# A change to a kernel

A Trainium2 kernel in raw Bass. Each change is traced through the code before it is run; then its result is given, and at the end why.

## The inputs

From the reference program:

~~~python
kernel_name = 'mk_adj_preln_d4_adj_r2_af1c97'
~~~

The reference program's inputs, by name, type and shape:

~~~text
x: float32 [1354, 256]
adj: float32 [1354, 1354]
L0_gnn_weight: float32 [256, 256]
L0_gnn_learnable_diag_1: float32 [256]
L0_gnn_bias: float32 [256]
L1_gnn_W_sa: float32 [256, 256]
L1_gnn_a_sa: float32 [1, 512]
L1_gnn_W_gcnb: float32 [256, 256]
L1_gnn_b_gcnb: float32 [256]
L1_gnn_Wa: float32 [1, 512]
L1_gnn_ba: float32 [1]
L1_gnn_Wb: float32 [1, 512]
L1_gnn_bb: float32 [1]
L2_gnn_W_stack: float32 [2, 256, 512]
L3_gnn_W1: float32 [256, 64]
L3_gnn_W2: float32 [64, 64]
L3_gnn_W3: float32 [256, 64]
L3_gnn_U1: float32 [2, 256, 256]
L3_gnn_U2: float32 [2, 256, 256]
L3_gnn_U3: float32 [2, 256, 256]
L3_gnn_gamma: float32 [256]
L3_gnn_beta: float32 [256]
~~~

## The kernel

This version passes the check below. Parts that the changes do not touch are left out, as marked.

~~~python
from contextlib import ExitStack
import concourse.bass as bass
from concourse import mybir
F32 = mybir.dt.float32
F32R = mybir.dt.float32r
U32 = mybir.dt.uint32
ALU = mybir.AluOpType
ACT = mybir.ActivationFunctionType
AX = mybir.AxisListType
P = 128
N = 1354
NT = -(-N // P)
NP = NT * P
# ... lines 14 to 18 left out
SLOPE = 0.01
P_NUC = 0.9
RT = 4
# ... lines 22 to 25 left out
COARSE_BITS = {"A0": 5, "A1": 8}
ACT_TILES = 4
DVE_TILES = NT - ACT_TILES
PJ = {name: NT * k for k, name in enumerate(["L0", "L1", "L2a", "L2b", "L3s", "L3q", "L3a"])}
GA = {name: NT * k for k, name in enumerate(["L0", "L1b", "L1a", "L2a", "L2b", "L3s", "L3t", "A0", "A1"])}
SCO = {name: NT * k for k, name in enumerate(["L2a", "L2b", "A0", "A1"])}
MSK = {name: NT * k for k, name in enumerate(["L1a", "L2a", "L2b"])}
KEEP = {name: NT * k for k, name in enumerate(["A0", "A1"])}
WPREP = {name: k + 1 for k, name in enumerate(["L0", "L1", "L1r", "L2a", "L2b", "L3s", "L3u", "L3q", "L3a"])}
NORM = {name: k + 1 for k, name in enumerate(["L0", "L1", "L2", "L3", "end"])}
def wait(eng, sem, value):
    if isinstance(value, int) and value <= 0:
        return
    eng.wait_ge(sem, value)
def pipeline(eng, *steps, peel=3, first=0, ring=2):
    def turn(t, place, static):
        for lag, step in steps:
            if static and not 0 <= t - lag < NT:
                continue
            step(t - lag, (place - lag) % ring)
    for t in range(first, peel):
        turn(t, t % ring, True)
    if peel < NT:
        assert (NT - peel) % ring == 0
        with eng.Fori(peel, NT - ring + 1, ring) as t:
            for k in range(ring):
# ... lines 52 to 57 stand in the diff
def build(nc, x, adjT, w0, d0, b0, w_sa, a_sa, w_gc, b_gc, wa, ba, wb, bb, w_l2, w1, w2, w3, u1, u2, u3, gamma,
          beta, out):
    with ExitStack() as ctx:
        def sb(name, shape, dt=F32, at=ctx):
            return at.enter_context(nc.sbuf_tensor(name, shape, dt))
        def sem(name):
            return ctx.enter_context(nc.semaphore(name))
# ... lines 65 to 67 left out
        FH = sb("feat_hi", [P, NT, D + 2], F32R)
# ... lines 69 to 71 left out
        TMP = sb("tmp", [P, NP])
# ... lines 73 to 79 left out
        stats = sb("stats", [P, NT, 6])
        mv = sb("mean_var", [P, NT, 2])
        var = sb("var_eps", [P, NT])
        std = sb("std", [P, NT])
        rstd = sb("rstd", [P, NT])
        nmr = sb("neg_mean_rstd", [P, NT])
        small = sb("small", [P, 36, NT])
        nmax, zsum, rz, rowsum, rrow, colsum, rcol = (small[:, k, :] for k in range(7))
        cut, mass, bits, cand, keep, zkept, rkept, target = (small[:, 7 + k, :] for k in range(8))
        den, rden, ra, rowsc, colsc = (small[:, 15 + k, :] for k in range(5))
        nudged, relu_sum, sign_sum, upper, below, above, strict, ties, qlim, short, over, acc, open_, tied, bad = (
            small[:, 20 + k, :] for k in range(15))
        top8 = sb("top8", [P, 3, NT, 8])
        flags = sb("flags", [P, 3])
        real = sb("real_row", [P, 1])
        flag_i = sb("flag_int", [1, 3], U32)
        vab = sb("vab", [P, NT, 3])
        tab = sb("tab", [P, NT, 2])
        bab = sb("bab", [P, 2])
        d1 = sb("d1", [P, KB])
        hT_H = SH[:, 0, 0:KB * RT, :].rearrange("p (k r) i -> p k r i", k=KB)
        hT_L = SL[:, 0, 0:KB * RT, :].rearrange("p (k r) i -> p k r i", k=KB)
        rows_in = TMP[:, 0:RT * D].rearrange("p (r d) -> p r d", r=RT)
        raw = TMP[:, 0:KB * 520].rearrange("p (k n) -> p k n", k=KB)
        strip = TMP[:, :].rearrange("p (j i) -> p j i", j=NT)
        expt = [Y[:, :, :].rearrange("p t d -> p (t d)")[:, b * NP:(b + 1) * NP] for b in range(2)]
        l1_strip = [*expt, TMP[:, :]]
        with ExitStack() as scope:
            AT = sb("adj_t", [P, NT, NP], F32, scope)
            with ExitStack() as s1:
                F2H = sb("feat2_hi", [P, NT, D + 2], F32R, s1)
                F2L = sb("feat2_lo", [P, NT, D + 2], F32R, s1)
                SLB = sb("s_left", [P, NP], F32, s1)
# ... lines 113 to 119 left out
            with ExitStack() as s2:
                TH = sb("whs_t_hi", [P, 4, NP], F32R, s2)
                TL = sb("whs_t_lo", [P, 4, NP], F32R, s2)
# ... lines 123 to 131 left out
        with ExitStack() as scope:
            E = sb("e_rows", [P, NT, N], F32, scope)
            with ExitStack() as s4:
                TQH = sb("qk_t_hi", [P, 2, NP], F32R, s4)
                TQL = sb("qk_t_lo", [P, 2, NP], F32R, s4)
            with ExitStack() as s5:
                EQ = sb("is_tie", [P, NT, N], mybir.dt.uint8, s5)
            hold = sb("qk_hold", [P, 4 * NP], F32, scope)
            AQH = sb("aq_hi", [P, 2, P], F32R, scope)
            AQL = sb("aq_lo", [P, 2, P], F32R, scope)
            VQH = sb("wqk_hi", [P, KB, D], F32R, scope)
            VQL = sb("wqk_lo", [P, KB, D], F32R, scope)
            UA = sb("u_rows_a", [P, NT, D], F32, scope)
            ET2 = sb("kept_tile", [P, NP], F32, scope)
            gam = sb("gamma_bcast", [P, D], F32, scope)
            bet = sb("beta_bcast", [P, D], F32, scope)
# ... lines 148 to 150 left out
        OUT = [ctx.enter_context(nc.psum_tensor(f"out{b}", [P, BANK], F32)) for b in range(2)]
        pbank = [[SC[:, 0:BANK], SC[:, BANK:2 * BANK], SC[:, 2 * BANK:]],
                 [OUT[0][:, :], OUT[1][:, :], TP[:, 2 * BANK:]]]
        TPS = TP[:, 0:NP].rearrange("p (j i) -> p j i", j=NT)
        ld_x, ld_adj, ld_small, ld_l1, ld_w, ld_late, stored = (sem(n) for n in (
            "ld_x", "ld_adj", "ld_small", "ld_l1", "ld_w", "ld_late", "stored"))
        consts = sem("consts")
        d_made = sem("d_made")
        raw_ready = sem("raw_ready")
        w_hi, w_lo = sem("w_hi"), sem("w_lo")
        w12_t, w12_c, w12_m, w12_d = (sem(n) for n in ("w12_t", "w12_c", "w12_m", "w12_d"))
        var_ready, std_ready, norm_ready = sem("var_ready"), sem("std_ready"), sem("norm_ready")
        h_rows = sem("h_made")
        staged = sem("rows_staged")
        turned = sem("rows_turned")
        turn_hi, turn_lo = sem("turn_hi"), sem("turn_lo")
        projected = sem("projected")
        proj_hi, proj_read = sem("proj_hi"), sem("proj_read")
        strip_hi, strip_lo = sem("strip_hi"), sem("strip_lo")
        gathered, gather_read = sem("gathered"), sem("gather_read")
        q_staged, scored, maxed, exped = (sem(n) for n in ("q_staged", "scored", "maxed", "exped"))
        strip_turned, masked, kept = sem("strip_turned"), sem("masked"), sem("kept")
        z_summed, scored_z, e_raw = sem("z_summed"), sem("lrelu_made"), sem("e_raw")
        gate_in, gate_out = sem("gate_in"), sem("gate_out")
        sig_out, x_l1 = sem("sig_out"), sem("x_l1")
        adj_plus = sem("adj_plus")
        cand_ready, act_mass, act_step = sem("cand_ready"), sem("act_mass"), sem("act_step")
        flag_ready, flag_sum = sem("flag_ready"), sem("flag_sum")
        general = {name: sem(f"general_{name}") for name in KEEP}
        tie_step = {name: sem(f"tie_step_{name}") for name in KEEP}
        second_look = {name: sem(f"second_look_{name}") for name in KEEP}
        raised = sem("raised")
        pads = sem("pads")
        col_sums = sem("col_sums")
        dve_done = sem("dve_done")
        fin, x_beta = sem("final_rows"), sem("x_plus_beta")
        dve_lead, dve_mid, dve_tail, dve_seq = (sem(n) for n in ("dve_lead", "dve_mid", "dve_tail", "dve_seq"))
        fin_a = sem("final_scaled")
# ... lines 189 to 191 left out
        def jrows(tile):
            return tile[:, 0:NP].rearrange("p (j i) -> p j i", j=NT)
        def turned_bank(b):
            return TP[:, BANK * b:BANK * b + D].rearrange("p (k i) -> p k i", k=KB)
        def turned_width(t, r):
            if r % 2:
                return t * P - P, 2 * P
            if isinstance(t, int) and t == NT - 1:
# ... lines 200 to 205 left out
        def cols(t):
            return bass.ds(t * P, P)
        @block.sync
        def _(sp):
# ... lines 210 to 219 left out
            sp.wait_ge(turned, PJ["L0"] + NT)
# ... lines 221 to 231 left out
            sp.wait_ge(strip_lo, GA["L2a"] + NT)
            sp.wait_ge(strip_hi, GA["L2a"] + NT)
            sp.dma_start(raw[:, :, 0:2 * D], w_rows(w_l2[1])).then_inc(ld_w, 16)
            sp.wait_ge(strip_lo, GA["L2b"] + NT)
            sp.wait_ge(strip_hi, GA["L2b"] + NT)
            sp.dma_start(raw[:, :, 0:D], w_rows(u1[0])).then_inc(ld_w, 16)
            sp.dma_start(raw[:, :, D:2 * D], w_rows(u2[0])).then_inc(ld_w, 16)
            sp.wait_ge(w_hi, WPREP["L3s"])
            sp.wait_ge(w_lo, WPREP["L3s"])
# ... lines 241 to 246 left out
            sp.wait_ge(strip_turned, SCO["A0"] + NT)
# ... lines 248 to 258 left out
        for name, count in (("L0", 1), ("L1", 6), ("L1r", 2), ("L2a", 1), ("L2b", 1), ("L3s", 2), ("L3u", 2),
# ... lines 260 to 263 left out
        def _(pool):
# ... lines 265 to 272 left out
            def lo_of_tmp(g0, src):
                def step(t, b):
                    wait(pool, strip_hi, g0 + t + 1)
                    wait(pool, gathered, g0 + t - 1)
                    pool.tensor_tensor(SL[:, b, :, :], jrows(src[t % 3 if len(src) == 3 else b]), SH[:, b, :, :].bitcast(F32),
                                       ALU.subtract).then_inc(strip_lo, 1)
                return step
            def stage_q(s0, kb, src_hi, src_lo, dst_hi, dst_lo):
                def step(t, b):
                    wait(pool, scored, s0 + t - 1)
                    pool.tensor_copy(dst_hi(b), src_hi[:, 0:kb, cols(t)])
                    pool.tensor_copy(dst_lo(b), src_lo[:, 0:kb, cols(t)]).then_inc(q_staged, 1)
                return step
            def q_l2(s0):
                return stage_q(s0, KB, TH, TL, lambda b: QH[:, b, :, :], lambda b: QL[:, b, :, :])
            def q_a(s0):
                return stage_q(s0, 1, TQH, TQL, lambda b: AQH[:, b:b + 1, :], lambda b: AQL[:, b:b + 1, :])
            pool.wait_ge(projected, PJ["L1"] + NT)
            def sum_z(t, b):
                wait(pool, strip_hi, GA["L1a"] + t - 2)
                wait(pool, strip_lo, GA["L1a"] + t - 2)
                if t == 2:
                    pool.wait_ge(w_hi, WPREP["L2a"])
                    pool.wait_ge(w_lo, WPREP["L2a"])
                pool.tensor_tensor(
                    jrows(l1_strip[t % 3]), SLB[:, cols(t)].rearrange("p (a i) -> p a i", a=1).broadcast_to([P, NT, P]),
                    vab[:, :, 2:3].broadcast_to([P, NT, P]), ALU.add).then_inc(z_summed, 1)
            pool.wait_ge(proj_read, PJ["L1"] + NT)
            pool.wait_ge(proj_hi, PJ["L1"] + NT)
            pipeline(pool, (0, sum_z), (2, lo_of_tmp(GA["L1a"], l1_strip)), peel=NT)
            for name in ("L2a", "L2b"):
                pool.wait_ge(proj_read, PJ[name] + NT)
                pool.wait_ge(proj_hi, PJ[name] + NT)
                pipeline(pool, (0, q_l2(SCO[name])), (2, lo_of_tmp(GA[name], [TMP, TMP])))
            pool.wait_ge(masked, MSK["L2b"] + NT)
# ... lines 308 to 310 left out
            for name, pj in (("A0", "L3q"), ("A1", "L3a")):
                pool.wait_ge(proj_read, PJ[pj] + NT)
                pool.wait_ge(proj_hi, PJ[pj] + NT)
                pipeline(pool, (0, q_a(SCO[name])))
# ... lines 315 to 319 left out
        def _(act):
            def split_w(name, dst, src):
                act.wait_ge(raw_ready, WPREP[name])
# ... lines 323 to 327 left out
            def stage_norm(p0):
                def step(t, r):
                    wait(act, turned, p0 + t - 3)
                    act.activation(rows_in[:, r:r + 1, :], X[:, bass.ds(t, 1), :], ACT.Relu,
                                   bias=nmr[:, bass.ds(t, 1)], scale=rstd[:, bass.ds(t, 1)]).then_inc(staged, 1)
                return step
            def stage_copy(p0, src):
                def step(t, r):
                    wait(act, turned, p0 + t - 3)
                    act.activation(rows_in[:, r:r + 1, :], src[:, bass.ds(t, 1), :], ACT.Copy).then_inc(staged, 1)
                return step
            def turn(p0):
                def step(t, r):
                    wait(act, turned, p0 + t + 1)
                    wait(act, projected, p0 + t - 2 - r % 2)
                    act.activation(hT_H[:, :, r, :], turned_bank(r % 2), ACT.Copy).then_inc(turn_hi, 1)
                return step
            def evac(p0, *parts):
                def step(t, r):
                    wait(act, projected, p0 + t + 1)
                    ins = None
                    for part in parts:
                        done = part(t, r)
                        ins = ins if done is None else done
# ... lines 352 to 358 stand in the diff
                        ins = act.activation(dst(c, n)[:, which, :], src, ACT.Copy)
                    return ins if turned_products(t, r, banks) else None
                return part
            def copy_part(dst, bank, c0, n, scale=None):
                def part(t, r):
                    b = r % 2
                    if scale is None:
                        return act.activation(dst(t), pbank[b][bank][:, c0:c0 + n], ACT.Copy)
                    return act.activation(dst(t), pbank[b][bank][:, c0:c0 + n], ACT.Copy,
                                          scale=scale[:, bass.ds(t, 1)])
                return part
            def hi_of_adj(g0):
                def step(t, b):
                    wait(act, gathered, g0 + t - 1)
                    act.activation(SH[:, b, :, :], AT[:, :, cols(t)], ACT.Copy).then_inc(strip_hi, 1)
                return step
            def hi_of_tmp(g0, m0, src):
                def step(t, b):
                    wait(act, masked, m0 + t + 1)
                    wait(act, gathered, g0 + t - 1)
                    act.activation(SH[:, b, :, :], jrows(src[t % 3 if len(src) == 3 else b]), ACT.Copy).then_inc(strip_hi, 1)
                return step
            def exp_l2(s0):
                def step(t, b):
                    wait(act, maxed, s0 + t + 1)
                    wait(act, strip_turned, s0 + t - 1)
                    act.activation(expt[b][:, 0:N], SC[:, 0:N], ACT.Exp, bias=nmax[:, bass.ds(t, 1)],
                                   accum_out=zsum[:, bass.ds(t, 1)]).then_inc(exped, 1)
                return step
            fh = lambda n: (lambda t: FH[:, t, 0:n] if isinstance(t, int) else FH[:, bass.ds(t, 1), 0:n])
            split_w("L0", WH[:, :, 0:2 * D], raw[:, :, 0:2 * D])
            act.wait_ge(ld_x, 16)
            root("L0")
            act.wait_ge(w_lo, WPREP["L0"])
            project_rows(PJ["L0"], stage_norm(PJ["L0"]), copy_part(lambda t: FH[:, bass.ds(t, 1), 0:D], 0, D, D))
            act.wait_ge(projected, PJ["L0"] + NT)
            act.wait_ge(ld_adj, 16 * NT)
            for t in range(2):
                hi_of_adj(GA["L0"])(t, t)
# ... lines 398 to 400 left out
            pipeline(act, (0, hi_of_adj(GA["L0"])), first=2)
            act.wait_ge(gathered, GA["L0"] + NT)
            root("L1")
            act.wait_ge(w_lo, WPREP["L1r"])
            project_rows(
                PJ["L1"], stage_norm(PJ["L1"]), copy_part(lambda t: FH[:, bass.ds(t, 1), 0:D + 2], 0, 0, D + 2),
                copy_part(lambda t: F2H[:, bass.ds(t, 1), 0:D], 1, 0, D),
# ... lines 408 to 420 stand in the diff
            root("L2")
            act.wait_ge(x_l1, 1)
            def norm_h(t, r=0):
                act.activation(H[:, bass.ds(t, 1), :], X[:, bass.ds(t, 1), :], ACT.Relu, bias=nmr[:, bass.ds(t, 1)],
                               scale=rstd[:, bass.ds(t, 1)]).then_inc(h_rows, 1)
            for name in ("L2a", "L2b"):
                if name == "L2b":
                    split_w("L2b", WH[:, :, 0:2 * D], raw[:, :, 0:2 * D])
                    act.wait_ge(gather_read, GA["L2a"] + NT)
                act.wait_ge(w_lo, WPREP[name])
                act.wait_ge(gathered, GA[name])
                project_rows(
                    PJ[name], stage_norm(PJ[name]) if name == "L2a" else stage_copy(PJ[name], H), copy_part(lambda t: FH[:, bass.ds(t, 1), 0:D], 0, 0, D),
                    turned_part(lambda c, n: TH[:, :, bass.ds(c, n)], 2),
                    before=[(1, norm_h)] if name == "L2a" else [])
                act.wait_ge(pads, 1)
                act.wait_ge(projected, PJ[name] + NT)
                pipeline(act, (0, exp_l2(SCO[name])), (1, hi_of_tmp(GA[name], MSK[name], [TMP, TMP])))
            act.wait_ge(gathered, GA["L2b"] + NT)
            act.wait_ge(adj_plus, 1)
            for t in range(2):
                hi_of_adj(GA["L3s"])(t, t)
            root("L3")
            each_tile(act, norm_h)
            pipeline(act, (0, hi_of_adj(GA["L3s"])), first=2)
            split_w("L3s", WH[:, :, 0:2 * D], raw[:, :, 0:2 * D])
            split_w("L3u", VH[:, :, :], raw[:, :, 0:2 * D])
            act.wait_ge(gather_read, GA["L3s"] + NT)
            act.wait_ge(gate_in, 2)
            act.wait_ge(w_lo, WPREP["L3u"])
            project_rows(
                PJ["L3s"], stage_copy(PJ["L3s"], UG), copy_part(lambda t: FH[:, bass.ds(t, 1), 0:D], 1, 0, D, rrow),
                copy_part(lambda t: G2H[:, bass.ds(t, 1), :], 1, D, D, rcol))
            act.wait_ge(projected, PJ["L3s"] + NT)
            pipeline(act, (0, hi_of_adj(GA["L3t"])))
            split_w("L3q", VQH[:, :, :], raw[:, :, 0:D])
            act.wait_ge(gather_read, GA["L3t"] + NT)
            act.wait_ge(w_lo, WPREP["L3q"])
            project_rows(
                PJ["L3q"], stage_copy(PJ["L3q"], H), lambda t, r: act.activation(FH[:, bass.ds(t, 1), 0:D], H[:, bass.ds(t, 1), :], ACT.Copy),
                turned_part(lambda c, n: TQH[:, :, bass.ds(c, n)], 1))
            def exp_a(s0):
                def step(t, b):
                    wait(act, maxed, s0 + t + 1)
                    act.activation(E[:, bass.ds(t, 1), :], [SC, TP][b][:, 0:N], ACT.Exp, bias=nmax[:, bass.ds(t, 1)],
                                   accum_out=zsum[:, bass.ds(t, 1)]).then_inc(exped, 1)
                return step
            def coarse(name):
                out2 = UA[:, :, :].rearrange("p t d -> p (t d)")
                before = COARSE_BITS["A0"] if name == "A1" else 0
                with act.Fori(0, COARSE_BITS[name], 1) as i:
                    act.wait_ge(cand_ready, i + (before + 1))
                    for k in range(2 * ACT_TILES):
                        t = DVE_TILES + k // 2
                        if k >= 2:
                            act.wait_ge(act_step, i * (2 * ACT_TILES) + (before * 2 * ACT_TILES + k - 1))
                        act.activation(out2[:, (k % 2) * N:(k % 2 + 1) * N], E[:, t, :],
                                       [ACT.Relu, ACT.Sign][k % 2], bias=nudged[:, t:t + 1],
                                       accum_out=[relu_sum, sign_sum][k % 2][:, t:t + 1]).then_inc(act_step, 1)
            def hi_of_turned(g0, s0):
                def step(t, b):
                    wait(act, strip_turned, s0 + t + 1)
                    wait(act, gathered, g0 + t - 1)
                    act.activation(SH[:, b, :, :], TPS, ACT.Copy).then_inc(strip_hi, 1)
# ... lines 485 to 491 left out
            act.wait_ge(w_lo, WPREP["L3a"])
# ... lines 493 to 502 left out
            def last(t):
                act.activation(Y[:, bass.ds(t, 1), :], Y[:, bass.ds(t, 1), :], ACT.Identity,
                               bias=nmr[:, bass.ds(t, 1)], scale=rstd[:, bass.ds(t, 1)]).then_inc(fin_a, 1)
            each_tile(act, last)
        @block.tensor
        def _(pe):
            def turn(p0):
                def step(t, r):
                    b = r % 2
                    wait(pe, staged, p0 + t + 1)
                    wait(pe, turn_hi, p0 + t - 1)
                    wait(pe, turn_lo, p0 + t - 1)
                    for k in range(KB):
                        ins = pe.transpose(TP[:, BANK * b + k * P:BANK * b + (k + 1) * P],
                                           rows_in[:, r, k * P:(k + 1) * P], ident[:, :])
                    ins.then_inc(turned, 1)
                return step
# ... lines 520 to 541 left out
            def project(p0, body):
                def step(t, r):
                    wait(pe, turn_lo, p0 + t + 1)
                    wait(pe, turn_hi, p0 + t + 1)
                    wait(pe, proj_read, p0 + t - 1)
                    wait(pe, proj_hi, p0 + t - 1)
                    body(t, r).then_inc(projected, 1)
# ... lines 549 to 551 left out
            def gather(g0, *groups):
                def step(t, b):
                    wait(pe, strip_hi, g0 + t + 1)
                    wait(pe, strip_lo, g0 + t + 1)
                    wait(pe, gather_read, g0 + t - 1)
                    for c0, fh, fl, n in groups:
                        for m, (left, right) in enumerate([(SH, fh), (SL, fh), (SH, fl)]):
                            for j in range(NT):
                                ins = pe.matmul(OUT[b][:, c0:c0 + n], left[:, b, j, :], right[:, j, 0:n],
                                                start=(m == 0 and j == 0), stop=(m == 2 and j == NT - 1))
                    ins.then_inc(gathered, 1)
                return step
            def scores_l2(s0):
                def step(t, b):
                    wait(pe, q_staged, s0 + t + 1)
                    wait(pe, exped, s0 + t)
                    for c, n in CHUNKS:
                        for m, (q, k2) in enumerate([(QH, TH), (QL, TH), (QH, TL)]):
                            for k in range(KB):
                                ins = pe.matmul(SC[:, c:c + n], q[:, b, k, :], k2[:, KB + k, c:c + n],
                                                start=(m == 0 and k == 0), stop=(m == 2 and k == KB - 1))
                    ins.then_inc(scored, 1)
                return step
            def turn_l2(s0, m0):
                def step(t, b):
                    wait(pe, exped, s0 + t + 1)
                    wait(pe, masked, m0 + t)
                    for j in range(NT):
                        ins = pe.transpose(TP[:, j * P:(j + 1) * P], expt[b][:, j * P:(j + 1) * P], ident[:, :])
                    ins.then_inc(strip_turned, 1)
                return step
            def scores_a(s0):
                def step(t, b):
                    wait(pe, q_staged, s0 + t + 1)
                    wait(pe, exped, s0 + t - 1)
                    for c, n in CHUNKS:
                        for m, (q, k2) in enumerate([(AQH, TQH), (AQL, TQH), (AQH, TQL)]):
                            ins = pe.matmul([SC, TP][b][:, c:c + n], q[:, b, :], k2[:, 1, c:c + n], start=(m == 0),
                                            stop=(m == 2))
                    ins.then_inc(scored, 1)
                return step
            def turn_a(s0, k0, g0):
                def step(t, b):
                    wait(pe, kept, k0 + t + 1)
                    wait(pe, strip_hi, g0 + t)
                    wait(pe, strip_lo, g0 + t)
                    for j in range(NT):
                        ins = pe.transpose(TP[:, j * P:(j + 1) * P], kept_t[b][:, j * P:(j + 1) * P], ident[:, :])
                    ins.then_inc(strip_turned, 1)
                return step
            one = (0, FH, FL, D)
            pe.wait_ge(consts, 4)
            pe.wait_ge(w_lo, WPREP["L0"])
            project_rows(PJ["L0"], lambda t, r: rows_times(r, pbank[r % 2][0], WH, WL, 0, 2 * D))
            pe.wait_ge(proj_read, PJ["L0"] + NT)
            pe.wait_ge(proj_hi, PJ["L0"] + NT)
            pipeline(pe, (0, gather(GA["L0"], one)))
            pe.wait_ge(w_lo, WPREP["L1r"])
            pe.wait_ge(gather_read, GA["L0"] + NT)
            def proj_l1(t, r):
                bank = pbank[r % 2]
                rows_times(r, bank[0][:, 0:D + 6], WH, WL, 0, D + 6)
                rows_times(r, bank[1][:, 0:D], WH, WL, D + 6, D)
                return rows_times_turned(r, r + 1, bank[2][:, 0:P], WrH, WrL, 0)
            project_rows(PJ["L1"], proj_l1)
            pe.wait_ge(proj_read, PJ["L1"] + NT)
            pe.wait_ge(proj_hi, PJ["L1"] + NT)
            pe.wait_ge(raw_ready, WPREP["L1r"] + 0)
            pe.wait_ge(ld_w, LD["L1r"])
            for k in range(KB):
                ins = pe.transpose(TP[0:64, k * P:(k + 1) * P], raw[:, k, 0:64], ident[:, :])
            ins.then_inc(w12_t, 1)
            pe.wait_ge(w12_c, 1)
            for k in range(KB):
# ... lines 626 to 628 left out
            pipeline(pe, (0, gather(GA["L1b"], (0, FH, FL, D + 2))))
            pipeline(pe, (0, gather(GA["L1a"], (0, F2H, F2L, D + 2))))
# ... lines 631 to 633 left out
                return ins if both is None else both
            for name in ("L2a", "L2b"):
                pe.wait_ge(w_lo, WPREP[name])
                pe.wait_ge(w12_d, 1)
                pe.wait_ge(gather_read, GA[name])
                pe.wait_ge(masked, MSK[name])
                pe.wait_ge(exped, SCO[name]) if name != "L2a" else None
                project_rows(PJ[name], proj_l2)
                pe.wait_ge(proj_read, PJ[name] + NT)
                pe.wait_ge(proj_hi, PJ[name] + NT)
                pipeline(pe, (0, scores_l2(SCO[name])), (1, turn_l2(SCO[name], MSK[name])), (2, gather(GA[name], one)))
            pe.wait_ge(adj_plus, 2)
            pipeline(pe, (0, gather(GA["L3s"], (0, FH, FL, D + 2))))
            pe.wait_ge(w_lo, WPREP["L3u"])
            pe.wait_ge(gather_read, GA["L3s"] + NT)
# ... lines 649 to 651 left out
            project_rows(PJ["L3s"], proj_l3s)
            pe.wait_ge(proj_read, PJ["L3s"] + NT)
            pe.wait_ge(proj_hi, PJ["L3s"] + NT)
            pipeline(pe, (0, gather(GA["L3t"], one, (D, G2H, G2L, D))))
            pe.wait_ge(w_lo, WPREP["L3q"])
# ... lines 657 to 665 left out
            for name, pj in (("A0", "L3q"), ("A1", "L3a")):
                pe.wait_ge(proj_read, PJ[pj] + NT)
                pe.wait_ge(proj_hi, PJ[pj] + NT)
                pipeline(pe, (0, scores_a(SCO[name])))
# ... lines 670 to 673 left out
                pipeline(pe, (0, turn_a(SCO[name], KEEP[name], GA[name])), (1, gather(GA[name], one)))
                if name == "A0":
                    pe.wait_ge(w_lo, WPREP["L3a"])
# ... lines 677 to 679 left out
        def _(dve):
# ... lines 681 to 693 left out
            def stat(t, src):
                return dve.bn_stats(stats[:, bass.ds(t, 1), :], src[:, bass.ds(t, 1), :])
# ... lines 696 to 708 left out
            def split_w(name, dst, src, hi):
                dve.wait_ge(w_hi, WPREP[name])
                dve.tensor_tensor(dst, src, hi.bitcast(F32), ALU.subtract).then_inc(w_lo, 1)
            def turn(p0):
                def step(t, r):
                    wait(dve, turn_hi, p0 + t + 1)
                    wait(dve, projected, p0 + t - 2 - r % 2)
                    dve.tensor_tensor(hT_L[:, :, r, :], turned_bank(r % 2), hT_H[:, :, r, :].bitcast(F32),
                                      ALU.subtract).then_inc(turn_lo, 1)
                return step
# ... lines 719 to 724 left out
            def evac(p0, body):
                def step(t, r):
                    wait(dve, projected, p0 + t + 1)
                    wait(dve, proj_hi, p0 + t + 1)
                    body(t, r).then_inc(proj_read, 1)
                return step
            def project_rows(p0, body, peel=7):
                pipeline(dve, (2, turn(p0)), (4, evac(p0, body)), peel=peel, ring=RT)
            def lo_of_turned(t, r, dst_lo, dst_hi, banks):
                ins = None
                for c, n, src, which in turned_products(t, r, banks):
                    ins = lo(dst_lo[:, which, bass.ds(c, n)], src, dst_hi[:, which, bass.ds(c, n)])
# ... lines 737 to 739 left out
            def lo_of_adj(g0):
                def step(t, b):
                    wait(dve, strip_hi, g0 + t + 1)
                    wait(dve, gathered, g0 + t - 1)
                    lo(SL[:, b, :, :], AT[:, :, cols(t)], SH[:, b, :, :]).then_inc(strip_lo, 1)
                return step
            def read(g0, body):
                def step(t, b):
                    wait(dve, gathered, g0 + t + 1)
                    body(t, b).then_inc(gather_read, 1)
                return step
            one = lambda a, t: a[:, bass.ds(t, 1)]
            row = lambda a, t, n=D: a[:, bass.ds(t, 1), 0:n]
            dve.wait_ge(ld_small, 16 * 2)
            then(dve.tensor_scalar(d1[:, :], d1[:, :], 1.0, None, ALU.add))
            dve.wait_ge(ld_w, LD["L0"])
            for k in range(KB):
                ins = dve.tensor_scalar(raw[:, k, D:2 * D], raw[:, k, 0:D], d1[:, k:k + 1], None, ALU.mult)
            ins.then_inc(raw_ready, 1)
            split_w("L0", WL[:, :, 0:2 * D], raw[:, :, 0:2 * D], WH[:, :, 0:2 * D])
            dve.wait_ge(ld_x, 16)
            norm_stats("L0", X)
            link0 = chain(dve_tail, 1)
            def evac_l0(t, r):
                b = r % 2
                lo(row(FL, t), pbank[b][0][:, D:2 * D], row(FH, t))
                link0(t, 1, dve.tensor_tensor(row(X, t), row(X, t), pbank[b][0][:, 0:D], ALU.add))
                return dve.tensor_tensor(row(X, t), row(X, t), bcast[:, :], ALU.add)
            project_rows(PJ["L0"], evac_l0)
            dve.wait_ge(proj_read, PJ["L0"] + NT)
            dve.wait_ge(ld_adj, 16 * NT)
            for t in range(2):
                lo_of_adj(GA["L0"])(t, t)
            dve.wait_ge(ld_w, LD["L1"])
            dve.wait_ge(ld_l1, 16 * 4)
            for k in range(KB):
                for side in range(2):
                    then(dve.tensor_tensor_reduce(out=junk[:, :], in0=raw[:, k, D + 6:D + 6 + D],
                                                  in1=abc[:, side * D:(side + 1) * D], scale=1.0, scalar=0.0,
                                                  op0=ALU.mult, op1=ALU.add, accum_out=wlr[:, k, side:side + 1]))
            dve.tensor_copy(raw[:, :, D + 4:D + 5], wlr[:, :, 1:2])
            dve.memset(raw[:, :, D + 5:D + 6], 0.0).then_inc(raw_ready, 2)
            split_w("L1", WL[:, :, 0:D + 6 + D], raw[:, :, 0:D + 6 + D], WH[:, :, 0:D + 6 + D])
            split_w("L1r", WrL[:, :, :], wlr[:, :, 0:1].broadcast_to([P, KB, P]), WrH[:, :, :])
            dve.tensor_scalar(F2L[:, :, D:D + 2], onezero[:, :, :], 0.0, None, ALU.mult)
            link_x0 = chain(dve_mid, 1)
            def read_l0(t, b):
                link_x0(t, 1, dve.tensor_tensor(row(X, t), row(X, t), OUT[b][:, 0:D], ALU.subtract))
# ... lines 788 to 797 stand in the diff
            then(dve.tensor_scalar(colsum, colsum, 1.0, 1e-12, ALU.add, ALU.max))
            then(dve.reciprocal(rcol, colsum))
            def evac_l1(t, r):
                b = r % 2
                lo(row(FL, t, D + 2), pbank[b][0][:, 0:D + 2], row(FH, t, D + 2))
                lo(row(F2L, t), pbank[b][1][:, 0:D], row(F2H, t))
                return dve.tensor_copy(vab[:, bass.ds(t, 1), :], pbank[b][0][:, D + 2:D + 5])
            project_rows(PJ["L1"], evac_l1)
            dve.wait_ge(w12_t, 1)
# ... lines 807 to 816 stand in the diff
                ins = dve.tensor_scalar(tab[:, :, c:c + 1], tab[:, :, c:c + 1], bab[:, c:c + 1], None, ALU.add)
            ins.then_inc(gate_in, 1)
            dve.wait_ge(ld_w, LD["L2a"])
            mark(raw_ready)
            split_w("L2a", WL[:, :, 0:2 * D], raw[:, :, 0:2 * D], WH[:, :, 0:2 * D])
# ... lines 822 to 832 stand in the diff
                dve.scalar_tensor_tensor(out=e, in0=AT[:, :, cols(t)], scalar=0.0, in1=e, op0=ALU.not_equal,
                                         op1=ALU.mult).then_inc(masked, 1)
            def read_l1a(t, b):
                link_t(t, 1, dve.tensor_scalar(one(den, t), OUT[b][:, D:D + 1], 1e-5, None, ALU.add))
                link_t(t, 2, dve.reciprocal(one(rden, t), one(den, t)))
                link_t(t, 3, dve.tensor_tensor(one(ra, t), one(rden, t), tab[:, bass.ds(t, 1), 0], ALU.mult))
                link_t(t, 4, dve.tensor_scalar(row(U1B, t), row(U1B, t), tab[:, bass.ds(t, 1), 1], None, ALU.mult))
                return dve.scalar_tensor_tensor(out=row(U1B, t), in0=OUT[b][:, 0:D], scalar=one(ra, t), in1=row(U1B, t),
# ... lines 841 to 844 left out
                then(dve.tensor_tensor(X[:, t0:t1, :], X[:, t0:t1, :], U1B[:, t0:t1, :], ALU.add))
                for t in range(t0, t1):
                    stat(t, X)
# ... lines 848 to 854 stand in the diff
            dve.wait_ge(dve_done, 1)
            norm_stats("L2")
            for b in range(2):
                ins = dve.memset(expt[b][:, N:NP], 0.0)
            ins.then_inc(pads, 1)
            mark(x_l1)
            for name in ("L2a", "L2b"):
                last = name == "L2b"
                if last:
                    dve.wait_ge(gather_read, GA["L2a"] + NT)
                    dve.wait_ge(ld_w, LD["L2b"])
                    mark(raw_ready)
                    split_w("L2b", WL[:, :, 0:2 * D], raw[:, :, 0:2 * D], WH[:, :, 0:2 * D])
                def evac_l2(t, r):
                    ins = lo(row(FL, t), pbank[r % 2][0][:, 0:D], row(FH, t))
# ... lines 870 to 872 left out
                def top(t, b):
                    wait(dve, scored, SCO[name] + t + 1)
                    dve.tensor_reduce(one(nmax, t), SC[:, 0:N], AX.X, ALU.max, negate=True).then_inc(maxed, 1)
                def mask(t, b):
                    wait(dve, strip_turned, SCO[name] + t + 1)
                    wait(dve, strip_hi, GA[name] + t)
                    wait(dve, strip_lo, GA[name] + t)
                    dve.tensor_tensor(strip, TPS, AT[:, :, cols(t)], ALU.mult).then_inc(masked, 1)
                link2 = chain(dve_tail, 4 if last else 2)
                def read_l2(t, b):
                    wait(dve, exped, SCO[name] + t + 1)
# ... lines 884 to 886 left out
                    ins = dve.scalar_tensor_tensor(out=row(H, t), in0=vrow[:, :], scalar=SLOPE, in1=vrow[:, :],
# ... lines 888 to 892 left out
                    return ins
                pipeline(dve, (0, top), (1, mask), (2, read(GA[name], read_l2)))
            dve.wait_ge(gather_read, GA["L2b"] + NT)
# ... lines 896 to 901 stand in the diff
                then(lo(FL[:, t0:t1, 0:D], H[:, t0:t1, :], FH[:, t0:t1, 0:D]))
            mark(adj_plus)
            dve.wait_ge(ld_w, LD["L3s"])
            mark(raw_ready)
# ... lines 906 to 912 stand in the diff
            split_w("L3s", WL[:, :, 0:2 * D], raw[:, :, 0:2 * D], WH[:, :, 0:2 * D])
            dve.wait_ge(ld_w, LD["L3u"])
            dve.wait_ge(gate_in, 2)
            mark(raw_ready)
            split_w("L3u", VL[:, :, :], raw[:, :, 0:2 * D], VH[:, :, :])
            link_s = chain(dve_tail, 1)
            def evac_l3s(t, r):
                b = r % 2
                dve.scalar_tensor_tensor(out=row(FL, t), in0=pbank[b][1][:, 0:D], scalar=one(rrow, t),
                                         in1=row(FH, t).bitcast(F32), op0=ALU.mult, op1=ALU.subtract)
# ... lines 923 to 928 left out
            project_rows(PJ["L3s"], evac_l3s)
            dve.wait_ge(proj_read, PJ["L3s"] + NT)
# ... lines 931 to 936 left out
            pipeline(dve, (0, lo_of_adj(GA["L3t"])), (1, read(GA["L3t"], read_l3t)))
# ... lines 938 to 941 left out
            dve.memset(raw[:, :, 192:256], 0.0).then_inc(raw_ready, 1)
            split_w("L3q", VQL[:, :, :], raw[:, :, 0:D], VQH[:, :, :])
            def evac_l3q(t, r):
                lo_of_turned(t, r, TQL, TQH, 1)
                return lo(row(FL, t), row(H, t), row(FH, t))
            project_rows(PJ["L3q"], evac_l3q)
            dve.wait_ge(consts, 5)
            for name in ("A0", "A1"):
                def top_a(t, b):
                    wait(dve, scored, SCO[name] + t + 1)
                    dve.tensor_reduce(one(nmax, t), [SC, TP][b][:, 0:N], AX.X, ALU.max, negate=True).then_inc(maxed, 1)
                pipeline(dve, (0, top_a))
                dve.wait_ge(exped, SCO[name] + NT)
                n = int(name == "A1")
                dve.tensor_scalar(target, zsum, P_NUC, None, ALU.mult)
                for kt in kept_t:
                    ins = dve.memset(kt[:, N:NP], 0.0)
                then(ins)
                def search(s, turns, base, own):
# ... lines 961 to 964 left out
                    with dve.Fori(0, turns, 1) as i:
# ... lines 966 to 974 left out
                        if own < NT:
                            dve.tensor_scalar(nudged, cand, -(1.0 - 2.0 ** -20), None,
                                              ALU.mult).then_inc(cand_ready, 1)
                        first = done[0]
# ... lines 979 to 986 left out
                        if own < NT:
                            dve.wait_ge(act_step, i * (2 * ACT_TILES) + ((n * COARSE_BITS["A0"] + 1) * 2 * ACT_TILES))
# ... lines 989 to 1132 left out
                def raise_taken(t, b):
                    wait(dve, strip_turned, SCO[name] + t - 1)
# ... lines 1135 to 1141 left out
                def lo_turned(t, b):
                    wait(dve, strip_hi, GA[name] + t + 1)
                    wait(dve, gathered, GA[name] + t - 1)
                    lo(SL[:, b, :, :], TPS, SH[:, b, :, :]).then_inc(strip_lo, 1)
# ... lines 1146 to 1155 left out
                pipeline(dve, (0, raise_taken), (1, keep_e), (2, lo_turned), (3, read(GA[name], read_a)),
                         peel=NT)
# ... lines 1158 to 1201 left out
~~~

## The check

Each version is built for the chip and then run in the instruction-level simulator with its race detector on. The run must end, and the outputs must be finite and agree with the reference within bounds. A version can fail by a data race, a semaphore race, a deadlock, NaN or inf, wrong values, a read of memory that it has not written, or a refusal by the build. The simulator fills memory that was never written with NaN and refuses most reads of bytes that still belong to an earlier tile. The race detector takes semaphore waits and drains, with what follows from them, as order. Queue order serves between TensorE's matmuls and transposes, except in the row-tile case below; on another engine it does not order a compute instruction's write after an earlier compute instruction's read, whatever the distance. It also counts as data races, when nothing orders them, two engines on one PSUM bank and 32-partition quadrant, reads included; two matmuls from different row tiles of one tiling mode into one bank and quadrant; and two Pool instructions in which different Q7 cores both read or both write the same 16 partitions, the cores being counted from each operand's start partition. A wait on an engine's compute instruction covers its earlier compute instructions. Most reads of SBUF or PSUM bytes last written under another tensor's name are refused, padding included.

## Change 1, to the kernel above

~~~diff
--- before.py
+++ after.py
@@ -52,6 +52,11 @@
                 turn(t + k, (peel + k) % ring, False)
     for t in range(NT, NT + max(lag for lag, _ in steps)):
         turn(t, t % ring, True)
+def later(step, first):
+    def rest(t, place):
+        if not isinstance(t, int) or t >= first:
+            step(t, place)
+    return rest
 def each_tile(eng, step):
     with eng.Fori(0, NT, 1) as t:
         step(t)
@@ -352,7 +357,7 @@
                     ins.then_inc(proj_hi, 1)
                 return step
             def project_rows(p0, stage, *parts, peel=7, before=()):
-                pipeline(act, *before, (0, stage), (2, turn(p0)), (4, evac(p0, *parts)), peel=peel, ring=RT)
+                pipeline(act, (2, turn(p0)), (0, stage), *before, (4, evac(p0, *parts)), peel=peel, ring=RT)
             def turned_part(dst, banks):
                 def part(t, r):
                     for c, n, src, which in turned_products(t, r, banks):
@@ -408,13 +413,15 @@
                 copy_part(lambda t: SLB[:, cols(t)], 2, 0, P))
             act.wait_ge(projected, PJ["L1"] + NT)
             pipeline(act, (0, hi_of_adj(GA["L1b"])))
+            def exp_l1(t, b):
+                wait(act, scored_z, t + 1)
+                act.activation(l1_strip[t % 3], l1_strip[t % 3], ACT.Exp, scale=-1.0).then_inc(e_raw, 1)
+            for t in range(2):
+                exp_l1(t, t)
             split_w("L2a", WH[:, :, 0:2 * D], raw[:, :, 0:2 * D])
             act.wait_ge(gate_in, 1)
             act.activation(tab[:, :, :], tab[:, :, :], ACT.Sigmoid).then_inc(gate_out, 1)
-            def exp_l1(t, b):
-                wait(act, scored_z, t + 1)
-                act.activation(l1_strip[t % 3], l1_strip[t % 3], ACT.Exp, scale=-1.0).then_inc(e_raw, 1)
-            pipeline(act, (0, exp_l1), (1, hi_of_tmp(GA["L1a"], MSK["L1a"], l1_strip)), peel=NT)
+            pipeline(act, (0, later(exp_l1, 2)), (1, hi_of_tmp(GA["L1a"], MSK["L1a"], l1_strip)), peel=NT)
             for t0, t1 in PIECES:
                 act.wait_ge(gather_read, GA["L1a"] + t1)
                 act.activation(U1B[:, t0:t1, :], U1B[:, t0:t1, :], ACT.Sigmoid).then_inc(sig_out, 1)
@@ -788,10 +795,7 @@
                 return stat(t, X)
             def sum_column(t, b):
                 dve.tensor_reduce(one(colsum, t), AT[:, bass.ds(t, 1), :], AX.X, ALU.add).then_inc(col_sums, 1)
-            def lo_after_two(t, b):
-                if not isinstance(t, int) or t >= 2:
-                    lo_of_adj(GA["L0"])(t, b)
-            pipeline(dve, (0, lo_after_two), (1, read(GA["L0"], read_l0)), (0, sum_column))
+            pipeline(dve, (0, later(lo_of_adj(GA["L0"]), 2)), (1, read(GA["L0"], read_l0)), (0, sum_column))
             dve.wait_ge(gather_read, GA["L0"] + NT)
             norm_stats("L1")
             dve.wait_ge(col_sums, NT)
@@ -807,10 +811,19 @@
             dve.tensor_copy(raw[0:64, 1, 128:128 + D], TP[0:64, 0:D]).then_inc(w12_c, 1)
             dve.wait_ge(w12_m, 1)
             dve.tensor_copy(W12[:, :, :], TP[:, BANK:BANK + 128].rearrange("p (k n) -> p k n", k=KB)).then_inc(w12_d, 1)
+            def z_l1(t, b):
+                wait(dve, z_summed, t + 1)
+                z = l1_strip[t % 3]
+                dve.scalar_tensor_tensor(out=z, in0=z, scalar=SLOPE, in1=z, op0=ALU.mult,
+                                         op1=ALU.max).then_inc(scored_z, 1)
+            def z_early(t, b):
+                if isinstance(t, int) and t in (1, NT - 1):
+                    k = (1, NT - 1).index(t)
+                    z_l1(k, k)
             def read_l1b(t, b):
                 dve.tensor_copy(tab[:, bass.ds(t, 1), :], OUT[b][:, D:D + 2])
                 return dve.tensor_tensor(row(U1B, t), OUT[b][:, 0:D], bgc[:, :], ALU.add)
-            pipeline(dve, (0, lo_of_adj(GA["L1b"])), (1, read(GA["L1b"], read_l1b)))
+            pipeline(dve, (0, lo_of_adj(GA["L1b"])), (1, read(GA["L1b"], read_l1b)), (1, z_early))
             dve.wait_ge(gather_read, GA["L1b"] + NT)
             then(dve.tensor_tensor(tab[:, :, :], tab[:, :, :], vab[:, :, 0:2], ALU.add))
             for c in range(2):
@@ -822,11 +835,6 @@
             dve.wait_ge(w_lo, WPREP["L2a"])
             dve.wait_ge(gate_out, 1)
             link_t = chain(dve_tail, 4)
-            def z_l1(t, b):
-                wait(dve, z_summed, t + 1)
-                z = l1_strip[t % 3]
-                dve.scalar_tensor_tensor(out=z, in0=z, scalar=SLOPE, in1=z, op0=ALU.mult,
-                                         op1=ALU.max).then_inc(scored_z, 1)
             def mask_l1(t, b):
                 wait(dve, e_raw, t + 1)
                 e = jrows(l1_strip[t % 3])
@@ -848,7 +856,7 @@
             def add_early(t, b):
                 if t >= NT - 2:
                     add_piece(t - (NT - 2))
-            pipeline(dve, (1, mask_l1), (0, z_l1), (3, read(GA["L1a"], read_l1a)),
+            pipeline(dve, (1, mask_l1), (0, later(z_l1, 2)), (3, read(GA["L1a"], read_l1a)),
                      (3, add_early), peel=NT)
             add_piece(2)
             mark(dve_done)
@@ -896,6 +904,8 @@
             norm_stats("L3")
             dve.tensor_copy(FH[:, :, D:D + 2], onezero[:, :, :])
             dve.tensor_scalar(FL[:, :, D:D + 2], onezero[:, :, :], 0.0, None, ALU.mult)
+            for t in range(2):
+                lo_of_adj(GA["L3s"])(t, t)
             for t0, t1 in PIECES:
                 dve.wait_ge(h_rows, NT + t1)
                 then(dve.tensor_copy(FH[:, t0:t1, 0:D], H[:, t0:t1, :]))
@@ -906,7 +916,7 @@
             def read_l3s(t, b):
                 dve.tensor_copy(one(rowsum, t), OUT[b][:, D:D + 1])
                 return dve.tensor_copy(row(UG, t), OUT[b][:, 0:D])
-            pipeline(dve, (0, lo_of_adj(GA["L3s"])), (1, read(GA["L3s"], read_l3s)))
+            pipeline(dve, (0, later(lo_of_adj(GA["L3s"]), 2)), (1, read(GA["L3s"], read_l3s)))
             dve.wait_ge(gather_read, GA["L3s"] + NT)
             then(dve.tensor_scalar(rowsum, rowsum, 1e-12, None, ALU.max))
             dve.reciprocal(rrow, rowsum).then_inc(gate_in, 1)
~~~

### Trace

1. Hunks in diff order.
 - `later(step, first)` is a new helper. It skips a step for int t below `first`.
 - ACT `project_rows` changes order from before, stage, turn, evac to turn, stage, before, evac. It touches rows_in (TMP), hT_H, H, and the semaphores staged, turn_hi and h_rows.
 - ACT `exp_l1(0)` and `exp_l1(1)` move ahead of `split_w("L2a")` and the Sigmoid. They touch l1_strip[0..1], scored_z and e_raw.
 - The DVE L0 pipeline uses `later` in place of `lo_after_two`.
 - DVE `z_l1` is defined earlier, and `z_early` joins the L1b pipeline at lag 1. It touches l1_strip, z_summed and scored_z.
 - The old definition of `z_l1` goes, and the L1a pipeline uses `later(z_l1, 2)`.
 - DVE `lo_of_adj(GA["L3s"])` for tiles 0 and 1 moves before the PIECES loop. It touches SL, strip_hi and strip_lo.

2. Constants. NT = ceil(1354/128) = 11. GA gives L0 = 0, L1b = 11, L1a = 22, L2a = 33. PJ L1 = 11. With ring 2 and peel 3, the static turns are 0, 1, 2; the Fori covers turns 3 to 10 with a non-int t; with lag 1 the tail is turn 11.

3. ACT `project_rows`: can turn before stage make a cycle? In turn t the step `turn(p0)` handles tile t-2 and waits `turned >= p0+t-1`. PE turning tile t-2 needs `staged >= p0+t-1`, and that tile was staged two turns earlier. PE also needs turn_hi and turn_lo at p0+t-3, both from earlier tiles. The `projected` wait is p0+t-4 for even r and p0+t-5 for odd r. To reach p0+t-4, tile t-5 must be projected, which needs proj_hi of p0+t-6, tile t-7's evacuation; that ran at turn t-3. There is no cycle.

4. Slot reuse after the reorder. `stage(t)` overwrites the rows_in slot of tile t-4 and waits `turned, p0+t-3`, which covers it. `turn` overwrites hT_H of the tile four back under `projected, p0+t-2-r%2`, at least p0+t-3. These waits travel with their steps, so moving the steps keeps the order that this slot reuse needs. norm_h(t-1) now follows stage(t); both read X, and only norm_h writes H. The exped increments consumed by DVE in L2a come after all of norm_h on ACT, so that wait covers them. Closed.

5. The L0 `later(lo_of_adj(GA["L0"]), 2)` has the same test as the removed function: static t = 0, 1 are skipped and a Fori t runs. It is equivalent.

6. When does `z_early` fire? The pipeline passes t - lag. Turn 1 gives t = 0: skip. Turn 2 gives t = 1, so `k = 0` and `z_l1(0, 0)` runs. In turns 3 to 10 t is not an int: skip. Turn 11 gives t = 10 = NT-1, so `k = 1` and `z_l1(1, 1)` runs. Each early tile runs once, and `later(z_l1, 2)` resumes at 2, so scored_z still totals 11.

7. What does `z_l1(0)` need? It begins with `wait(dve, z_summed, t + 1)`, so z_summed >= 1. The printed source is Pool's `sum_z`. Pool runs `pipeline(pool, (0, sum_z), (2, lo_of_tmp(...)), peel=NT)`, all static, and its first call is `sum_z(0)`. The body begins:
 `wait(pool, strip_hi, GA["L1a"] + t - 2)`
 `wait(pool, strip_lo, GA["L1a"] + t - 2)`
 At t = 0 both values are 22 - 2 = 20. `wait` skips only values <= 0, so these waits are real. The diff does not alter them.

8. Who brings strip_lo to 20? L0 ends at 11. L1b tile k brings it to 12+k, by DVE's `lo_of_adj(GA["L1b"])`. Value 20 needs tile 8, issued in turn 8 of the same DVE pipeline. The counts agree with the gather's `wait(pe, strip_lo, g0 + t + 1)`.

9. Run the DVE queue.
 - Turn 0: lo tile 0, strip_lo 12.
 - Turn 1: lo tile 1, strip_lo 13; read tile 0.
 - Turn 2: lo tile 2 waits gathered >= 12, strip_lo 14; read tile 1 waits gathered >= 13; then z_l1(0) waits z_summed >= 1.
 DVE stops here with strip_lo = 14. It cannot reach turn 3, since its queue is strict FIFO and the wait precedes everything later.

10. Could anything else release it? Pool sits at strip_lo >= 20 before its first z_summed increment. `lo_of_tmp` also increments strip_lo, but it comes on Pool at lag 2, after sum_z(0), sum_z(1) and sum_z(2). ACT increments strip_hi only: hi tile 3 needs gathered >= 13 and hi tile 4 needs gathered >= 14, and PE gathers tile 3 only at strip_lo >= 15. ACT reaches strip_hi = 15 and, after gather tile 2 (gathered 14), 16, then stops. So PE, ACT, Pool and DVE all stand still. The cycle is DVE on z_summed, Pool on strip_lo, strip_lo on DVE.

11. Is the later z_early harmless on its own? At turn 11 DVE has strip_lo = 22, and sum_z(1) needs 21, so that one would be met. Only the k = 0 placement at turn 2 precedes its precondition. The unprinted Pool lines 265 to 272 stand before these waits; an extra z_summed increment there would break the t+1 counting of z_l1, and no printed line hints at one.

12. ACT early exps: `exp_l1(0)` and `exp_l1(1)` follow the L1b hi pipeline and need scored_z 1 and 2. Pool's sum_z(2) waits w_hi of L2a, which ACT makes after exp_l1(1); that needs only sum_z(1). No second cycle appears.

13. L3s: DVE's lo of tiles 0 and 1 needs strip_hi GA["L3s"]+1 and +2. ACT issues those hi copies after `adj_plus, 1` and before `root("L3")`, so they do not depend on the later PIECES loop. The first adj_plus mark is in lines left out. `later` then skips tiles 0 and 1, and the count is kept.

14. Weighing. The reorder of steps 3 and 4 and the L3s move close. Step 9's stall does not depend on timing: DVE must wait for z_summed >= 1 with strip_lo at 14, while the only printed producer waits for 20. It comes in L1, before any output is written. The forecast is a deadlock.

Verdict before the run: it deadlocks (chance of passing: 3 in 100).

### Result

The version deadlocked.

~~~text
DeadlockException: Deadlock detected!
simulate(): machine quiescent with 6 timeline(s) still parked — deadlock:
  Core 0: PL waits for ACT, ACT waits for PE, PE waits for PL.
  The program has branches, so an instruction said to be still to come may never run.
  Core 0: PL is stuck at I-125 (EventSemaphore, just before kernel.py:302): strip_hi (Sem127) is 16 and must be >= 20. ACT I-686 (Activation, kernel.py:378) adds 1 on each pass of its loop, and ACT is stuck in that loop at I-9357; 42 more instructions would add to it.
  Core 0: ACT is stuck at I-9357 (FusedRegOps, just before kernel.py:378): gathered (Sem129) is 14 and must be >= 15. PE I-2607 (Matmult, kernel.py:567) would add 1, but comes 33 instructions after I-2573, where PE is stuck; 36 more instructions would add to it.
  Core 0: PE is stuck at I-2573 (RegisterAlu, just before kernel.py:567): strip_lo (Sem128) is 14 and must be >= 15. PL I-137 (TensorTensor, kernel.py:282) would add 1, but comes 8 instructions after I-125, where PL is stuck; 54 more instructions would add to it.
  Core 0: SP is stuck at I-84 (EventSemaphore, just before kernel.py:239): strip_lo (Sem128) is 14 and must be >= 44. DVE I-6568 (TensorTensor, kernel.py:746) would add 1, but comes 6 instructions after I-6556, where DVE is stuck; 54 more instructions would add to it.
  Core 0: DVE is stuck at I-6556 (TensorScalarPtr, kernel.py:817): z_summed (Sem138) is 0 and must be >= 1. PL I-126 (TensorTensor, kernel.py:302) would add 1, but comes 1 instruction after I-125, where PL is stuck; 10 more instructions would add to it.
~~~

## Trying a fix

Steps 6 to 10 found this fault. DVE waits for `z_summed` 1 inside turn 2, PL waits first for `strip_hi` 20 (it is 16), and PE needs `strip_lo` 15 (it is 14). A repair must move `z_l1(0)` to static turn 11, keeping Pool's waits.

~~~diff
--- before.py
+++ after.py
@@ -818,7 +818,7 @@
                                          op1=ALU.max).then_inc(scored_z, 1)
             def z_early(t, b):
-                if isinstance(t, int) and t in (1, NT - 1):
-                    k = (1, NT - 1).index(t)
-                    z_l1(k, k)
+                if isinstance(t, int) and t == NT - 1:
+                    for k in range(2):
+                        z_l1(k, k)
             def read_l1b(t, b):
                 dve.tensor_copy(tab[:, bass.ds(t, 1), :], OUT[b][:, D:D + 2])
~~~

At turn 11 `strip_lo` and `strip_hi` can both reach 22, so `sum_z(0)` and `sum_z(1)`, which need 20 and 21, can run. `scored_z` reaches 2 before ACT's `split_w("L2a")`, on which `sum_z(2)` depends. `later(z_l1, 2)` keeps the total at 11. The risk is a second fault hidden so far, in the reordered `project_rows`, the early L3s copies or left-out lines; the printed waits close those places. Chance of passing: 89 in 100.

The patched version passed the check.

The run bears out the deadlock's cause, and the patch cures it; the patched version was not run on a chip. The try's "the printed waits close those places" claims too much: printed waits cannot close left-out lines, and for those only the passed check speaks. It keeps both early exps before `split_w("L2a")`, but gives up `z_l1(0)` at turn 2 of the L1b pipeline. "A repair must move `z_l1(0)`" is too strong: the strip waits of `sum_z` for tiles below 3 guard no earlier strip of L1a and are, by the printed lines, another place to mend. No run tested the reordered `project_rows` alone.

## Why change 1 failed

The deciding rule comes from the code: a wait placed in a FIFO queue must not stand ahead of increments that its own producer needs.

In the kernel before the change, `z_l1` ran only after the L1b pipeline, when both strip counts reach 22, so Pool's first waits did no harm.

A chip would hang too: these semaphore values can never be reached. The Trainium skill (Debugging Trainium Hangs) lists unsatisfiable semaphore waits as a cause of hangs.

The trace in hindsight. The forecast was right, and for the real cause: steps 7 to 9 decided it.

Step 10 is false in "Pool sits at strip_lo >= 20": the `strip_hi` wait comes first, and I-125 is parked there at 16 of 20. Its "Pool on strip_lo" has the same error; the cycle passes through ACT and PE before it reaches DVE. The message in turn names Pool's I-137 as the next `strip_lo` increment, but the nearer one is DVE's own `lo_of_adj(GA["L1b"])`, queued behind I-6556.

Step 4 is false in "only norm_h writes H": `read_l2` also writes `row(H, t)`, though within the reordered pair it holds.

The result settles step 11's doubt over left-out Pool lines, since `z_summed` was 0. The failing run stalled before the use of the reorder in L2a and before the L3s move. The patched version keeps both and passed, so it reached them, in line with steps 3, 4 and 13.

To carry over. When a consumer is moved into an earlier pipeline, recompute its producer's first waits with the real base offsets, and check that the moved wait does not stand ahead of the increments on the same queue that those waits need, directly or through other engines.
